# A change to a kernel

A Trainium2 kernel in raw Bass. Each change is traced through the code before it is run; then its result is given, and at the end why.

## The inputs

From the reference program:

~~~python
kernel_name = 'mk_recurrent_d1_jaxref_r8_9c4b99'
~~~

The reference program's inputs, by name, type and shape:

~~~text
L0_attn_u: float32 [2, 1024, 512]
L0_attn_Lambda_ri: float32 [64, 2]
L0_attn_p_ri: float32 [64, 2]
L0_attn_q_ri: float32 [64, 2]
L0_attn_Vc_ri: float32 [64, 64, 2]
L0_attn_Ct_ri: float32 [1, 64, 2]
L0_attn_Bp: float32 [64, 1]
L0_attn_D: float32 [1]
L0_attn_log_step: float32 [1]
L0_ffn_w1: float32 [1376, 512]
L0_ffn_w3: float32 [1376, 512]
L0_ffn_w2: float32 [512, 1376]
L0_ffn_lora_A1: float32 [16, 512]
L0_ffn_lora_B1: float32 [1376, 16]
L0_ffn_lora_A3: float32 [16, 512]
L0_ffn_lora_B3: float32 [1376, 16]
L0_ffn_lora_A2: float32 [16, 1376]
L0_ffn_lora_B2: float32 [512, 16]
~~~

## The kernel

This version passes the check below. Parts that the changes do not touch are left out, as marked.

~~~python
from contextlib import ExitStack
import numpy as np
import concourse.bass as bass
from concourse import mybir
ALU = mybir.AluOpType
ACT = mybir.ActivationFunctionType
F32 = mybir.dt.float32
F32R = mybir.dt.float32r
P = 128
D = 512
HID = 1376
R = 16
LORA_SCALE = 2.0
ROWS = 2048
NS = 64
BLK = 512
NBLK = ROWS // BLK
RT = BLK // P
DC = D // P
HT = (HID + P - 1) // P
EPS = 1e-5
COS, MASK, SIGN, MINUS_HALF, EULER, MINUS_ONE, EPSILON, EYE = 0, 4, 6, 7, 9, 10, 14, 16
MINUS_LOG_STEP, TWO_OVER_STEP, MINUS_RE, MINUS_IM = 0, 1, 2, 3
def hs(j):
    return min(P, HID - j * P)
PAIRED_FROM = 3
def group(t):
    if t < PAIRED_FROM:
        return t, hs(t)
    t0 = t - (t - PAIRED_FROM) % 2
    return t0, hs(t0) + hs(t0 + 1)
def group_end(t):
    return t if t < PAIRED_FROM else group(t)[0] + 1
def part_chunks(t):
    if t < PAIRED_FROM:
        return range(DC)
    h = t - group(t)[0]
    return range(h * DC // 2, (h + 1) * DC // 2)
def part_cols(t):
    return len(part_chunks(t)) * group(t)[1]
LINE = 256
def tile_units(t0):
    return -(-group(t0)[1] * 4 // LINE) * LINE // 4
JOINT = HT - 2
LAST = HID - (HT - 1) * P
APART = P // 2
SHARED = LAST - APART
JOINT_COLS = 2 * group(JOINT)[1]
JOINT_HI = {1: 0, 3: P + LAST}
JOINT_GATE, JOINT_LAST, JOINT_UP = (0, 2 * P + 2 * P), (P, 3 * P + 2 * P), (2 * P, 4 * P + 2 * P)
JOINT_APART = 3 * P
def up_units():
    tail = np.arange(JOINT * P, HID)
    return np.concatenate([np.arange(JOINT * P), tail[P + APART:], tail[:P], tail[P:P + APART]])
def w13_starts():
    at, top = {}, 0
    for t0 in sorted({group(t)[0] for t in range(HT)}):
        if t0 == JOINT:
            at[1, t0] = top
            top += DC * 2 * JOINT_COLS * 4
            continue
        for kind in (1, 3):
            at[kind, t0] = top
            top += 2 * DC * tile_units(t0) * 4
    return at, top
W13_AT, W13_BYTES = w13_starts()
PART_AT = [sum(part_cols(u) for u in range(t)) for t in range(HT)]
ST_COLS = 2 * D + HID
MV_COLS = 2 * HID + D
LORA_COLS = ST_COLS + MV_COLS
A_COL = {1: 0, 3: D, 2: 2 * D}
B_COL = {1: ST_COLS, 3: ST_COLS + HID, 2: ST_COLS + 2 * HID}
FIRST_COLS = {1: 2 * D, 3: 2 * D + 2 * P}
LORA_FIRST = 2 * D + 4 * P
LANES_ST, LANES_MV = ST_COLS * R // P, MV_COLS * R // P
STACK = ((1, 0), (0, 1), (0, 0))
STACK_STEP = P // R
FACTORS_BY_DVE = 832
PLAIN = {1: 1, 3: 1, 2: -1}
A_FIRST = {1: 0, 3: D}
FOLD_FIRST = [(1, 0), (3, 0), (1, 1), (3, 1)]
def folds(place, j):
    if j == 0 or j == HT - 1:
        return []
    if j == 1:
        return {"gate": [(2, 0), (1, 2)], "up": [(3, 2), (1, 3)], "down": [(2, 1)]}[place]
    if j == 2:
        return {"gate": [(1, 4)], "up": [(3, 3), (3, 4)], "down": [(2, 2)]}[place]
    if place == "down":
        return [(2, j)] if j < HT - 2 else [(2, HT - 2), (2, HT - 1)]
    return [(1 if place == "gate" else 3, j + 2)] if j < HT - 2 else []
FOLDS = FOLD_FIRST + [f for j in range(HT) for p in ("gate", "up", "down") for f in folds(p, j)]
FOLD_NO = {f: n for n, f in enumerate(FOLDS)}
POOL_LO = [(1, 3), (3, 3), (3, 4)]
DVE_LO = [f for f in FOLDS if f not in POOL_LO]
NORM_AT_FIRST = {(HT - 1, "up"): (0,), (HT - 1, "down"): (1,), "out": (2, 3)}
SPLIT_AT_FIRST = {(HT - 1, "down"): (0,), "out": (1, 2, 3)}
NORM_AT = {(5, "down"): (0,), (6, "down"): (1,), (7, "down"): (2,), (8, "down"): (3,), "out": ()}
SPLIT_AT = {(6, "down"): (0,), (7, "down"): (1,), (8, "down"): (2,), (9, "down"): (3,), "out": ()}
MOMENTS_AT_FIRST = {(4, "down"): (0,), (5, "down"): (1,), (6, "down"): (2, 3)}
MOMENTS_AT = {(r, "down"): (r,) for r in range(RT)}
RECIPROCAL_AT = [(2, "down"), (3, "down")]
KAPPA_AT, KROW_AT = (5, "gate"), (6, "down")
TOEPLITZ_AT = (9, "up")
def spare_uses():
    uses = [("fold", f) for f in FOLD_FIRST] + [("B",)]
    for j in range(HT):
        for place in ("gate", "up", "down"):
            uses += [("fold", f) for f in folds(place, j)]
            if (j, place) == KAPPA_AT:
                uses.append(("kappa",))
            if (j, place) == KROW_AT:
                uses.append(("krow",))
    return uses
def spare_table():
    table, count = {}, [0, 0]
    for n, use in enumerate(spare_uses()):
        table[use] = (n % 2, count[n % 2])
        count[n % 2] += 1
    for c in (0, 1):
        table["conv", 0, c] = (c, count[c])
    return table
SPARE = spare_table()
def spare(b, use, first):
    if first:
        return SPARE[use]
    bank, n = SPARE["conv", 0, use[2]]
    return bank, n + b
def s4_constants():
    L = D
# ... lines 131 to 139 left out
    powers = np.tile([-0.5, -0.5, np.e, -1.0, -1.0, -1.0, -1.0, EPS, EPS], (P, 1))
# ... lines 141 to 147 left out
def build(nc, x, xT, w1, w3, w2, lora, lora_st, lora_mv, s4_lanes, s4_vc, s4_bp, s4_scalars, trig, lanes, dft, outT):
    ctx = ExitStack()
    with ctx:
        base = (nc.sbuf_base + 63) // 64 * 64
        def at(name, shape, off, dt=F32):
            return nc.alloc_sbuf_tensor_at(name, shape, dt, offset=base + off)
        top = [0]
        def put(name, shape, dt=F32, line=32):
            off = (top[0] + line - 1) // line * line
            top[0] = off + int(np.prod(shape[1:])) * 4
            return at(name, shape, off, dt)
# ... lines 159 to 167 left out
        lst = put("lora_stack", [P, LORA_COLS], F32R)
# ... lines 169 to 190 left out
        lr = at("lora_first", [P, LORA_FIRST], W13_AT[1, 7])
        spread = at("lora_spread", [P, LANES_ST + LANES_MV], W13_AT[3, 3])
        spread_hl = at("lora_spread_split", [P, 2, LANES_ST + LANES_MV], W13_AT[1, 5], F32R)
        s4_tile = 5
        top[0] = w2f_off + s4_tile * 2 * D * 4
# ... lines 196 to 206 left out
        xres = at("xres", [P, half_res + DC * BLK], lora_off)
        gate = at("gate", [P, 2, BLK], lora_off + DC * BLK * 4)
        rows_next = at("rows_next", [P, 2, D], lora_off + (DC + 2) * BLK * 4)
        scale_rows = at("scale_rows", [P, 2, BLK], lora_off + (DC + 4) * BLK * 4)
# ... lines 211 to 213 left out
        k_dram = nc.dram_tensor("k_scratch", [P, P + D], F32, kind="Internal")
        scales_dram = nc.dram_tensor("scales_scratch", [2, BLK], F32, kind="Internal")
        def bank(name):
            return ctx.enter_context(nc.psum_tensor(name, [P, BLK], F32))
        h1, h3 = bank("h1"), bank("h3")
        sp = [bank("spare0"), bank("spare1")]
        f = [bank(f"f{i}") for i in range(DC)]
        conv = [sp[0], sp[1], h3, h1]
        OUT_ORDER, LAST_ORDER = (3, 2, 1, 0), (3, 0, 1, 2)
        HALVES = (slice(0, BLK // 2), slice(BLK // 2, BLK))
        last_halves = (conv[LAST_ORDER[3]], f[LAST_ORDER[0]])
        def sem(name):
            return ctx.enter_context(nc.semaphore(name))
        x_in = [sem(f"x_in{i}") for i in range(RT)]
        rows_in = [sem(f"rows_in{i}") for i in range(2)]
        raw_in = [sem(f"raw_in{i}") for i in range(6)]
        lora_in, const_in = sem("lora_in"), sem("const_in")
        spread_in, stack_in, stack_cleared = sem("spread_in"), sem("stack_in"), sem("stack_cleared")
        s4_in, trig_in, bvec_in, dft_in = sem("s4_in"), sem("trig_in"), sem("bvec_in"), sem("dft_in")
        res0_in, res_in = sem("res0_in"), sem("res_in")
        scale_rows_in, tz_in = sem("scale_rows_in"), sem("tz_in")
        out_done, scales_stored, k_stored = sem("out_done"), sem("scales_stored"), sem("k_stored")
        stats_done, stats_seen, moments_ready = sem("stats_done"), sem("stats_seen"), sem("moments_ready")
        eps_added, rstd_ready, shift_step, shift_ready = map(sem, ("eps_added", "rstd_ready", "shift_step", "shift_ready"))
        first_eps, first_rstd, first_shift = sem("first_eps"), sem("first_rstd"), sem("first_shift")
        half_set, factors_dve, factors_pool = sem("half_set"), sem("factors_dve"), sem("factors_pool")
        xn_ready, xt_turned = sem("xn_ready"), sem("xt_turned")
        scaled, normed = sem("scaled"), sem("normed")
        xhi_done, xlo_done = sem("xhi_done"), sem("xlo_done")
        fold_ready, fold_added, whi_done = sem("fold_ready"), sem("fold_added"), sem("whi_done")
        wlo_done, wlo_pool = sem("wlo_done"), sem("wlo_pool")
        spread_hi, spread_lo = sem("spread_hi"), sem("spread_lo")
        spare_free = [sem("spare_free0"), sem("spare_free1")]
        h1_ready, h3_ready, silu_done, g_done = map(sem, ("h1_ready", "h3_ready", "silu_done", "g_done"))
        ghi_done, glo_done, g_used = map(sem, ("ghi_done", "glo_done", "g_used"))
        shared_moved, apart_moved, ups_added = sem("shared_moved"), sem("apart_moved"), sem("ups_added")
        g_cleared, table_loaded = sem("g_cleared"), sem("table_loaded")
# ... lines 251 to 261 left out
        def joint_lows(j):
            c0, c1 = part_chunks(j)[0], part_chunks(j)[-1] + 1
            n = SHARED + P
            return [(joint[:, c0:c1, JOINT_LAST[1] + LAST:JOINT_LAST[1] + LAST + n], slice(0, n),
                     joint[:, c0:c1, JOINT_HI[3]:JOINT_HI[3] + n]),
                    (joint[:, c0:c1, JOINT_APART + APART:JOINT_APART + P], slice(n, n + APART),
                     joint[:, c0:c1, JOINT_APART:JOINT_APART + APART])]
        def w13_tile(kind, j, hl):
            t0 = group(j)[0]
            if t0 == JOINT:
                s = (JOINT_GATE if kind == 1 else JOINT_UP)[hl]
                return joint[:, :, s:s + P]
            n = DC * tile_units(t0)
            s = W13_AT[kind, t0] // 4 + hl * n
            u = (j - t0) * P
            return w13[:, s:s + n].rearrange("p (c u) -> p c u", c=DC)[:, :, u:u + P]
        def folded(kind, j, hl):
            if kind == 2:
                return w2f[0:hs(j), j, hl, :]
            t0, units = group(j)
            chunks = part_chunks(j)
            if t0 == JOINT:
                s = JOINT_HI[kind] if hl == 0 else JOINT_GATE[1]
                return joint[:, chunks[0]:chunks[-1] + 1, s:s + units]
            n = DC * tile_units(t0)
            s = W13_AT[kind, t0] // 4 + hl * n
            return w13[:, s:s + n].rearrange("p (c u) -> p c u", c=DC)[:, chunks[0]:chunks[-1] + 1, 0:units]
        def raw_slot(kind, j):
            return (kind - 1) * 2 + j % 2
        def raw_tile(kind, j):
            s = raw_slot(kind, j)
            if kind == 2:
                return raw[0:hs(j), s, :]
            return raw[:, s, 0:part_cols(j)].rearrange("p (c u) -> p c u", u=group(j)[1])
        def fold_cols(kind, j):
            return D if kind == 2 else part_cols(j)
        def wait_split(eng, kind, j):
            if (kind, j) in POOL_LO:
                eng.wait_ge(wlo_pool, POOL_LO.index((kind, j)) + 1)
            else:
                eng.wait_ge(wlo_done, DVE_LO.index((kind, j)) + 1)
        def resid(par, c):
            return xres[:, bass.ds(par * half_res + c * BLK, BLK)]
        def gate_last(n):
            return gate[:, n, :] if n < 2 else rows_next[:, n - 2, :]
        def row_tile(b, r):
            if isinstance(b, int) and b < 2:
                return (xn, rows_1)[b][:, r, :]
            return rows_next[:, r % 2, :]
        def wait_residual(eng, b):
            if isinstance(b, int) and b == 0:
                eng.wait_ge(res0_in, 16)
            else:
                eng.wait_ge(res_in, 16 * b)
        def wait_group(eng, kind, j):
            for t in range(group(j)[0], group_end(j) + 1):
                wait_split(eng, kind, t)
        block = ctx.enter_context(nc.Block())
        @block.sync
        def _(sync):
            def load_rows(b, pair):
                src = x[bass.ds(b * BLK, BLK), :].rearrange("(p r) d -> p r d", r=RT)[:, 2 * pair:2 * pair + 2, :]
                if isinstance(b, int) and b < 2:
                    dst = rows_1[:, 2 * pair:2 * pair + 2, :]
                else:
                    sync.wait_ge(stats_done, b * RT + 2 * pair)
                    dst = rows_next[:, :, :]
                sync.dma_start(dst, src).then_inc(rows_in[pair], 16)
            def store_scales(b):
                sync.wait_ge(shift_ready, b * (RT // 2))
                sync.dma_start(scales_dram[:, :].rearrange("k (p r) -> p k r", r=RT), scales[:, :, :]) \
                    .then_inc(scales_stored, 16)
            def spread_scales(b):
                sync.wait_ge(scales_stored, 16 * b)
                row = bass.AP(tensor=scales_dram, offset=0, ap=[[0, P], [BLK, 2], [1, BLK]])
                sync.dma_start(scale_rows[:, :, :], row).then_inc(scale_rows_in, 16)
            def load_raw(kind, j):
                if j >= 2:
                    wait_split(sync, kind, j - 2)
                if kind == 2:
                    src = w2[j * P:j * P + hs(j), :]
                else:
                    src = (w1 if kind == 1 else w3)[:, PART_AT[j]:PART_AT[j] + part_cols(j)]
                s = raw_slot(kind, j)
                dst = raw[0:hs(j), s, :] if kind == 2 else raw[:, s, 0:part_cols(j)]
                sync.dma_start(dst, src).then_inc(raw_in[s], 16)
            def load_residual(b, par):
                dst = xres[:, bass.ds(par * half_res, DC * BLK)].rearrange("p (c r) -> p c r", c=DC)
                src = xT[:, :, bass.ds(b * BLK, BLK)]
                sync.dma_start(dst, src).then_inc(res0_in if isinstance(b, int) and b == 0 else res_in, 16)
            def store(b, par):
                for n, c in enumerate(OUT_ORDER):
                    sync.wait_ge(res_done, b * DC + n + 1)
                    sync.dma_start(outT[c * P:(c + 1) * P, bass.ds(b * BLK, BLK)], resid(par, c)).then_inc(out_done, 16)
            def load_tile(r):
                sync.dma_start(xn[:, r, :], x[r * P:(r + 1) * P, :]).then_inc(x_in[r], 16)
            load_tile(0)
            sync.wait_ge(factors_dve, 1)
            sync.wait_ge(factors_pool, 1)
            sync.dma_start(lr[0:P:STACK_STEP, :], lora).then_inc(lora_in, 16)
            sync.dma_start(lane_c[:, :], lanes).then_inc(const_in, 16)
            load_raw(1, 0)
            load_tile(3)
            load_raw(3, 0)
            sync.dma_start(spread[:, 0:LANES_ST], lora_st).then_inc(spread_in, 16)
            sync.dma_start(spread[:, LANES_ST:LANES_ST + LANES_MV], lora_mv).then_inc(spread_in, 16)
            for kind, j in FOLD_FIRST[2:] + [(2, 0)]:
                load_raw(kind, j)
            sync.dma_start(lane_d[:, :], s4_lanes).then_inc(s4_in, 16)
            sync.dma_start(scal[:, :], s4_scalars.to_broadcast([P, 2])).then_inc(s4_in, 16)
            sync.dma_start(bp_sb[:, :], s4_bp).then_inc(bvec_in, 16)
            sync.dma_start(vc_sb[:, :], s4_vc).then_inc(bvec_in, 16)
            sync.wait_ge(spread_lo, 1)
            sync.wait_ge(stack_cleared, 2)
            for n, (st, mv) in enumerate(STACK):
                for hl, cols, lane_cols in ((st, slice(0, ST_COLS), slice(0, LANES_ST)),
                                            (mv, slice(ST_COLS, LORA_COLS), slice(LANES_ST, LANES_ST + LANES_MV))):
                    sync.dma_start(lst[n:P:STACK_STEP, cols].bitcast(F32).rearrange("r (k c) -> r k c", k=P // R),
                                   spread_hl[:, hl, lane_cols].bitcast(F32)).then_inc(stack_in, 16)
            early = [(1, 2), (3, 2), (1, 3), (2, 1), (3, 3)]
            for kind, j in early[:2]:
                load_raw(kind, j)
            sync.dma_start(trig_sb[:, :, :].rearrange("p a l -> p (a l)"), trig.to_broadcast([P, 2 * D])) \
                .then_inc(trig_in, 16)
            for kind, j in early[2:]:
                load_raw(kind, j)
            sync.dma_start(dft_sb[:, :, :], dft).then_inc(dft_in, 16)
            later = [f_ for f_ in FOLDS[len(FOLD_FIRST):] if f_ not in early + [(2, 0)]]
            for kind, j in later[:6]:
                load_raw(kind, j)
            load_rows(1, 0)
            load_rows(1, 1)
            sync.wait_ge(xt_turned, RT)
            load_residual(1, 1)
            for kind, j in later[6:]:
                load_raw(kind, j)
            store_scales(1)
            sync.wait_ge(fold_ready, len(FOLDS))
            spread_scales(1)
            load_residual(0, 0)
# ... lines 402 to 410 left out
            b, par = NBLK - 1, (NBLK - 1) % 2
            parts = [(c, slice(0, BLK)) for c in LAST_ORDER[:3]] + [(LAST_ORDER[3], cols) for cols in HALVES]
            for i, (c, cols) in enumerate(parts):
                sync.wait_ge(res_done, b * DC + i + 1)
                sync.dma_start(outT[c * P:(c + 1) * P, b * BLK + cols.start:b * BLK + cols.stop], resid(par, c)[:, cols]) \
                    .then_inc(out_done, 16)
            sync.wait_ge(out_done, (NBLK * DC + 1) * 16)
        @block.scalar
        def _(act):
            def fold_hi(kind, j):
                act.wait_ge(fold_added, FOLD_NO[kind, j] + 1)
                if (kind, j) == (1, rows_tile):
                    act.wait_ge(stats_done, 2 * RT)
                nc.scalar.copy(folded(kind, j, 0), raw_tile(kind, j)).then_inc(whi_done, 1)
            def rows_hi(r):
                act.wait_ge(xt_turned, r + 1)
                nc.scalar.copy(xt[:, 0, 0, :, r * P:(r + 1) * P],
                               f[r][:, :].rearrange("p (c u) -> p c u", c=DC)).then_inc(xhi_done, 1)
            def next_hi(b, c, par):
                act.wait_ge(normed, (b - 1) * DC + c + 1)
                nc.scalar.copy(xt[:, par, 0, c, :], xnt[:, par, 1, c, :]).then_inc(xhi_done, 1)
            def hidden(b, j):
                t = b * HT + j
                act.wait_ge(h1_ready, t + 1)
                if not (isinstance(b, int) and t == 0):
                    act.wait_ge(glo_done, t)
                if j == HT - 1:
                    nc.scalar.activation(g[0:LAST, :], h1[0:LAST, :], ACT.Silu).then_inc(silu_done, 1)
                    if not isinstance(b, int) or b > 0:
                        act.wait_ge(g_done, b * HT)
                    nc.scalar.copy(ups[APART:LAST, :], h1[LAST:P, :]).then_inc(shared_moved, 1)
                    return
                nc.scalar.activation(g[:, :], h1[:, :], ACT.Silu).then_inc(silu_done, 1)
            def move_apart(b):
                act.wait_ge(h3_ready, b * HT + HT)
                nc.scalar.copy(ups[0:APART, :], h3[APART:P, :]).then_inc(apart_moved, 1)
            def hidden_hi(b, j):
                t = b * HT + j
                if j == HT - 1:
                    move_apart(b)
                act.wait_ge(g_done, t + 1)
                if j > 0:
                    act.wait_ge(g_used, b * (HT - 1) + j)
                elif not isinstance(b, int) or b > 0:
                    act.wait_ge(f_ready, b * DC)
                nc.scalar.copy(ghl[:, 0, :], g[:, :]).then_inc(ghi_done, 1)
            def rows_norm(r):
                act.wait_ge(first_shift, r + 1)
                nc.scalar.activation(xn[:, r, :], xn[:, r, :], ACT.Identity, bias=scales[:, 1, r:r + 1],
                                     scale=scales[:, 0, r:r + 1]).then_inc(xn_ready, 1)
            def last_gate(b):
                act.wait_ge(res_done, b * DC)
                for n, c in enumerate(LAST_ORDER):
                    act.wait_ge(f_ready, b * DC + n + 1)
                    nc.scalar.activation(gate_last(n), f[c][:, :], ACT.Silu).then_inc(gate_done, 1)
            def out_gate(b):
                for n, c in enumerate(OUT_ORDER):
                    e = b * DC + n
                    act.wait_ge(f_ready, e + 1)
                    if n >= 2 or not isinstance(b, int) or b > 0:
                        act.wait_ge(res_done, e - 1)
                    nc.scalar.activation(gate[:, n % 2, :], f[c][:, :], ACT.Silu).then_inc(gate_done, 1)
            def body(b, par_next, first, last):
                norm_at = NORM_AT_FIRST if first else NORM_AT
                for j in range(HT):
                    for place in ("gate", "up", "down"):
# ... lines 477 to 497 left out
                        if first and (j, place) == KROW_AT:
# ... lines 499 to 503 left out
                            act.sem_inc(spare_free[SPARE[("krow",)][0]], 1)
                        if first and (j, place) == TOEPLITZ_AT:
                            act.wait_ge(tz_in, 16)
                            nc.scalar.copy(tzs[:, 0, :], tz[:, :]).then_inc(tz_hi, 1)
# ... lines 508 to 516 left out
            nc.scalar.activation(g[:, P:P + 1], g[:, 0:1], ACT.Silu).then_inc(table_loaded, 1)
            nc.scalar.copy(lst[:, ST_COLS:LORA_COLS], g[:, 0:1].to_broadcast([P, MV_COLS])).then_inc(stack_cleared, 1)
            rows_norm(0)
            rows_norm(1)
            fold_hi(1, 0)
            rows_hi(0)
            act.wait_ge(spread_in, 32)
            nc.scalar.copy(spread_hl[:, 0, :], spread[:, :]).then_inc(spread_hi, 1)
            rows_norm(2)
            rows_hi(1)
# ... lines 527 to 529 left out
            rows_hi(3)
            fold_hi(1, 1)
            fold_hi(3, 1)
            hidden(0, 0)
            act.wait_ge(b_ready, 1)
            nc.scalar.copy(bvec[:, :], sp[SPARE[("B",)][0]][:, 0:2]).then_inc(b_copied, 1)
            act.wait_ge(b_copied, 1)
            act.sem_inc(spare_free[SPARE[("B",)][0]], 1)
            body(0, 1, True, False)
            with act.Fori(1, NBLK - 1) as b:
                body(b, (b + 1) % 2, False, False)
            body(NBLK - 1, None, False, True)
        @block.vector
        def _(dve):
            def fold_add(kind, j):
                n = FOLD_NO[kind, j]
                bk = SPARE["fold", (kind, j)][0]
                dve.wait_ge(raw_in[raw_slot(kind, j)], 16 * (j // 2 + 1))
                dve.wait_ge(fold_ready, n + 1)
                rt = raw_tile(kind, j)
                low = sp[bk][0:rt.shape[0], 0:fold_cols(kind, j)]
                if kind != 2:
                    low = low.rearrange("p (c u) -> p c u", u=group(j)[1])
                nc.vector.scalar_tensor_tensor(out=rt, in0=low,
                                               scalar=LORA_SCALE, in1=rt, op0=ALU.mult, op1=ALU.add) \
                    .then_inc(fold_added, 1)
                dve.wait_ge(fold_added, n + 1)
                dve.sem_inc(spare_free[bk], 1)
            def fold_lo(kind, j):
                if (kind, j) in POOL_LO:
                    return
                dve.wait_ge(whi_done, FOLD_NO[kind, j] + 1)
                if kind == 3 and j >= JOINT:
                    for part, (low, units, high) in enumerate(joint_lows(j)):
                        ins = nc.vector.tensor_tensor(low, raw_tile(kind, j)[:, :, units], high.bitcast(F32), ALU.subtract)
                    ins.then_inc(wlo_done, 1)
                    return
                nc.vector.tensor_tensor(folded(kind, j, 1), raw_tile(kind, j), folded(kind, j, 0).bitcast(F32),
                                        ALU.subtract).then_inc(wlo_done, 1)
            def rows_moments(b, r):
                i = b * RT + r
                if isinstance(b, int) and b == 0:
                    dve.wait_ge(x_in[r], 16)
                else:
                    dve.wait_ge(rows_in[r // 2], 16 * b)
                nc.vector.bn_stats(stats[:, r % 2, :], row_tile(b, r)).then_inc(stats_done, 1)
                dve.wait_ge(stats_done, i + 1)
                dve.sem_inc(stats_seen, 1)
                nc.vector.bn_aggr(moments[:, r, :], stats[:, r % 2, :]).then_inc(moments_ready, 1)
            def rows_first(r):
                rows_moments(0, r)
                dve.wait_ge(moments_ready, r + 1)
                nc.vector.tensor_scalar(scales[:, 0, r:r + 1], moments[:, r, 1:2], EPS, None, ALU.add).then_inc(first_eps, 1)
            def rows_lo(r):
                dve.wait_ge(xhi_done, r + 1)
                nc.vector.tensor_tensor(xt[:, 0, 1, :, r * P:(r + 1) * P],
                                        f[r][:, :].rearrange("p (c u) -> p c u", c=DC),
                                        xt[:, 0, 0, :, r * P:(r + 1) * P].bitcast(F32),
                                        ALU.subtract).then_inc(xlo_done, 1)
            def next_shift(b, c, par):
                dve.wait_ge(scaled, (b - 1) * DC + c + 1)
                part = xnt[:, par, 1, c, :]
                nc.vector.tensor_tensor(part, part, scale_rows[:, 1, :], ALU.add).then_inc(normed, 1)
            def next_lo(b, c, par):
                dve.wait_ge(xhi_done, b * DC + c + 1)
                nc.vector.tensor_tensor(xt[:, par, 1, c, :], xnt[:, par, 1, c, :],
                                        xt[:, par, 0, c, :].bitcast(F32), ALU.subtract).then_inc(xlo_done, 1)
            def hidden_mul(b, j):
                t = b * HT + j
                dve.wait_ge(silu_done, t + 1)
                dve.wait_ge(h3_ready, t + 1)
                if j == HT - 1:
                    dve.wait_ge(shared_moved, b + 1)
                    dve.wait_ge(apart_moved, b + 1)
                    nc.vector.tensor_tensor(ups[0:APART, :], ups[0:APART, :], h3[0:APART, :], ALU.add).then_inc(ups_added, 1)
                    dve.wait_ge(ups_added, b + 1)
                    nc.vector.tensor_tensor(g[0:LAST, :], g[0:LAST, :], ups[:, :], ALU.mult).then_inc(g_done, 1)
                    return
                nc.vector.tensor_tensor(g[:, :], g[:, :], h3[:, :], ALU.mult).then_inc(g_done, 1)
            def hidden_lo(b, j):
                t = b * HT + j
                dve.wait_ge(ghi_done, t + 1)
                nc.vector.tensor_tensor(ghl[:, 1, :], g[:, :], ghl[:, 0, :].bitcast(F32),
                                        ALU.subtract).then_inc(glo_done, 1)
            def last_sum(b, par):
                steps = [(n, conv[c], slice(0, BLK)) for n, c in enumerate(LAST_ORDER[:3])]
                steps += [(3, out, cols) for out, cols in zip(last_halves, HALVES)]
                wait_residual(dve, b)
                for i, (n, out, cols) in enumerate(steps):
                    part = gate_last(n)[:, cols]
                    dve.wait_ge(gate_done, b * DC + n + 1)
                    dve.wait_ge(conv_ready, b * DC + i + 1)
                    nc.vector.tensor_tensor(part, part, out[:, cols], ALU.mult).then_inc(conv_used, 1)
                    dve.wait_ge(conv_used, b * DC + i + 1)
                    sum_ = resid(par, LAST_ORDER[n])[:, cols]
                    nc.vector.tensor_tensor(sum_, sum_, part, ALU.add).then_inc(res_done, 1)
            def out_sum(b, par):
                for n, c in enumerate(OUT_ORDER):
# ... lines 628 to 687 left out
            dve.wait_ge(spread_hi, 1)
            nc.vector.tensor_tensor(spread_hl[:, 1, :], spread[:, :], spread_hl[:, 0, :].bitcast(F32), ALU.subtract) \
                .then_inc(spread_lo, 1)
            rows_lo(1)
            fold_lo(3, 0)
            rows_lo(2)
            rows_lo(3)
            fold_add(1, 1)
            fold_add(3, 1)
            fold_lo(1, 1)
            fold_lo(3, 1)
            hidden_mul(0, 0)
            body(0, 0, 1, True, False)
            with dve.Fori(1, NBLK - 1) as b:
                body(b, b % 2, (b + 1) % 2, False, False)
            body(NBLK - 1, (NBLK - 1) % 2, None, False, True)
        @block.tensor
        def _(pe):
            def take(b, use, first):
                bk, n = spare(b, use, first)
                if not isinstance(n, int) or n > 0:
                    pe.wait_ge(spare_free[bk], n)
                return sp[bk]
            def fold(kind, j):
                bankt = take(0, ("fold", (kind, j)), True)
                plain = j <= PLAIN[kind]
                a, bc = (A_FIRST[kind], FIRST_COLS[kind]) if plain else (A_COL[kind], B_COL[kind])
                fac = lr if plain else lst
                if (kind, j) == FOLDS[len(FOLD_FIRST)]:
                    pe.wait_ge(stack_in, 2 * len(STACK) * 16)
                if kind == 2:
                    mm = pe.matmul(bankt[0:hs(j), :], fac[:, a + j * P:a + j * P + hs(j)], fac[:, bc:bc + D],
                                   start=True, stop=True)
                else:
                    t0, units = group(j)
                    for n, c in enumerate(part_chunks(j)):
                        mm = pe.matmul(bankt[:, n * units:(n + 1) * units], fac[:, a + c * P:a + (c + 1) * P],
                                       fac[:, bc + t0 * P:bc + t0 * P + units], start=True, stop=True)
                mm.then_inc(fold_ready, 1)
            def turn_rows(r):
                pe.wait_ge(xn_ready, r + 1)
                for c in range(DC):
                    mm = pe.transpose(f[r][:, c * P:(c + 1) * P], xn[:, r, c * P:(c + 1) * P], lane_c[:, EYE:EYE + P])
                mm.then_inc(xt_turned, 1)
            def three(out, w, m, start, stop):
                pe.matmul(out, w[1], m[0], start=start, stop=False)
                pe.matmul(out, w[0], m[1], start=False, stop=False)
                return pe.matmul(out, w[0], m[0], start=False, stop=stop)
            def hidden(b, par, j, kind, out, rows=slice(0, BLK)):
                for c in range(DC):
                    if j == 0 and kind == 1 and not (isinstance(b, int) and b == 0):
                        pe.wait_ge(xlo_done, b * DC + c + 1)
                    mm = three(out[:, rows], [w13_tile(kind, j, hl)[:, c, :] for hl in (0, 1)],
                               [xt[:, par, hl, c, rows] for hl in (0, 1)], c == 0, c == DC - 1)
                return mm
            def hidden_last(b, par):
                for c in range(DC):
                    mm = three(h1[:, :], [joint[:, c, s:s + P] for s in JOINT_LAST],
                               [xt[:, par, hl, c, :] for hl in (0, 1)], c == 0, c == DC - 1)
                mm.then_inc(h1_ready, 1)
            def hidden_apart(b, par):
                for c in range(DC):
                    for hl in (1, 0):
                        mm = pe.matmul(h3[:, :], joint[:, c, JOINT_APART:JOINT_APART + P], xt[:, par, hl, c, :],
                                       start=(c == 0 and hl == 1), stop=(c == DC - 1 and hl == 0))
                mm.then_inc(h3_ready, 1)
            def keep_busy(n):
                for _ in range(n):
                    pe.matmul(h1[:, 0:P], g[:, 0:P], g[:, 0:P], start=True, stop=True)
            def start():
                lo, hi = slice(0, BLK // 2), slice(BLK // 2, BLK)
                pe.wait_ge(g_cleared, 1)
                keep_busy(11)
                pe.wait_ge(lora_in, 16)
                fold(1, 0)
                fold(3, 0)
                pe.wait_ge(const_in, 16)
                turn_rows(0)
                fold(1, 1)
                turn_rows(1)
                fold(3, 1)
                turn_rows(2)
                pe.wait_ge(whi_done, 1)
# ... lines 771 to 782 left out
                hidden(0, 0, 0, 1, h1, hi).then_inc(h1_ready, 1)
                bankt = take(0, ("B",), True)
                pe.wait_ge(bvec_in, 32)
                pe.matmul(bankt[:, 0:2], vc_sb[:, :], bp_sb[:, :], start=True, stop=True).then_inc(b_ready, 1)
                hidden(0, 0, 0, 3, h3, hi).then_inc(h3_ready, 1)
            def down_wait(b, j):
                t = b * HT + j
                pe.wait_ge(ghi_done, t + 1)
                pe.wait_ge(glo_done, t + 1)
                if j == 0 and (not isinstance(b, int) or b > 0):
                    pe.wait_ge(gate_done, b * DC)
            def down_chunk(j, c):
                return three(f[c][:, :], [w2f[:, j, hl, c * P:(c + 1) * P] for hl in (0, 1)],
                             [ghl[:, hl, :] for hl in (0, 1)], j == 0, j == HT - 1)
            def down(b, j):
                down_wait(b, j)
                for c in range(DC):
                    mm = down_chunk(j, c)
                mm.then_inc(g_used, 1)
            def convolve(b, par, c_out, first):
                t = b * HT + HT
                if c_out < 2:
                    out = take(b, ("conv", b, c_out), first)
                else:
                    if c_out == 3:
                        pe.wait_ge(shared_moved, b + 1)
                    pe.wait_ge((g_done, silu_done)[c_out - 2], t)
                    out = conv[c_out]
                for c in range(c_out + 1):
                    k = (c_out - c) * P
                    mm = three(out[:, :], [tzs[:, hl, k:k + P] for hl in (0, 1)],
                               [xt[:, par, hl, c, :] for hl in (0, 1)], c == 0, c == c_out)
                mm.then_inc(conv_ready, 1)
            def convolve_halves(b, par, c_out):
                pe.wait_ge(g_done, b * HT + HT)
                pe.wait_ge(gate_done, b * DC + 1)
                for out, cols in zip(last_halves, HALVES):
                    for c in range(c_out + 1):
                        s = (c_out - c) * P
                        mm = three(out[:, cols], [tzs[:, hl, s:s + P] for hl in (0, 1)],
                                   [xt[:, par, hl, c, cols] for hl in (0, 1)], c == 0, c == c_out)
                    mm.then_inc(conv_ready, 1)
            def extras(j, place):
                for kind, t in folds(place, j):
                    fold(kind, t)
                if (j, place) == KAPPA_AT:
                    bankt = take(0, ("kappa",), True)
                    pe.wait_ge(res_ready, 2)
                    pe.wait_ge(v_ready, 1)
                    for c in range(4):
                        mm = pe.matmul(bankt[:, 8 * c:8 * c + 8], res[:, c * P:(c + 1) * P], vmat[:, :],
                                       start=True, stop=True)
                    mm.then_inc(kappa_ready, 1)
                if (j, place) == KROW_AT:
                    bankt = take(0, ("krow",), True)
                    pe.wait_ge(dft_in, 16)
                    pe.wait_ge(coef_ready, 2)
                    for c in range(4):
                        half = slice(c // 2 * (D // 2), (c // 2 + 1) * (D // 2))
                        mm = pe.matmul(bankt[:, half], coef[:, c:c + 1].to_broadcast([P, P]), dft_sb[:, c, :],
                                       start=(c % 2 == 0), stop=(c % 2 == 1))
                    mm.then_inc(krow_ready, 1)
            def body(b, par, first, last):
                if first:
                    start()
                for j in range(1 if first else 0, HT):
# ... lines 849 to 859 left out
                    if first:
                        extras(j, "gate")
                    if first:
                        wait_group(pe, 3, j)
# ... lines 864 to 871 left out
                    if first:
                        extras(j, "up")
                    if j > 0:
                        if first:
# ... lines 876 to 905 left out
        def _(pool):
            steps = [0]
            def then(ins):
                steps[0] += 1
                ins.then_inc(s4_step, 1)
                pool.wait_ge(s4_step, steps[0])
            def ts(out, a, scalar, op):
                return nc.gpsimd.tensor_scalar(out, a, scalar, None, op)
            def tt(out, a, c, op):
                return nc.gpsimd.tensor_tensor(out, a, c, op)
            def rows_rstd(b, r):
                two, n = slice(r, r + 2), (b - 1) * (RT // 2) + r // 2 + 1
                pool.wait_ge(moments_ready, b * RT + r + 2)
                tt(scales[:, 0, two], moments[:, two, 1], lane_c[:, EPSILON:EPSILON + 2], ALU.add).then_inc(eps_added, 1)
                pool.wait_ge(eps_added, n)
                tt(scales[:, 0, two], scales[:, 0, two], lane_c[:, MINUS_HALF:MINUS_HALF + 2], ALU.pow) \
                    .then_inc(rstd_ready, 1)
                pool.wait_ge(rstd_ready, n)
                tt(scales[:, 1, two], moments[:, two, 0], scales[:, 0, two], ALU.mult).then_inc(shift_step, 1)
                pool.wait_ge(shift_step, n)
                tt(scales[:, 1, two], scales[:, 1, two], lane_c[:, MINUS_ONE:MINUS_ONE + 2], ALU.mult) \
                    .then_inc(shift_ready, 1)
            def next_scale(b, par):
                pool.wait_ge(scale_rows_in, 16 * b)
                pool.wait_ge(res_in, 16 * b)
                for c in range(DC):
                    tt(xnt[:, par, 1, c, :], resid(par, c), scale_rows[:, 0, :], ALU.mult).then_inc(scaled, 1)
# ... lines 933 to 935 left out
            pool.wait_ge(factors_pool, 1)
            nc.gpsimd.memset(lst[:, 0:ST_COLS].bitcast(F32), 0.0).then_inc(stack_cleared, 1)
            nc.gpsimd.memset(half[:, :], -0.5).then_inc(half_set, 1)
            pool.wait_ge(half_set, 1)
            for r in range(RT):
                pool.wait_ge(first_eps, r + 1)
                tt(scales[:, 0, r:r + 1], scales[:, 0, r:r + 1], half[:, :], ALU.pow).then_inc(first_rstd, 1)
                pool.wait_ge(first_rstd, r + 1)
                nc.gpsimd.tensor_scalar(scales[:, 1, r:r + 1], moments[:, r, 0:1], scales[:, 0, r:r + 1], -1.0,
                                        ALU.mult, ALU.mult).then_inc(first_shift, 1)
                pool.wait_ge(first_shift, r + 1)
            pool.wait_ge(const_in, 16)
            def fold_lo(kind, j):
                pool.wait_ge(whi_done, FOLD_NO[kind, j] + 1)
                tt(folded(kind, j, 1), raw_tile(kind, j), folded(kind, j, 0).bitcast(F32), ALU.subtract) \
                    .then_inc(wlo_pool, 1)
                pool.wait_ge(wlo_pool, POOL_LO.index((kind, j)) + 1)
            pool.wait_ge(s4_in, 16 * 2)
            then(ts(small[:, MINUS_LOG_STEP:MINUS_LOG_STEP + 1], scal[:, 1:2], -1.0, ALU.mult))
            then(tt(small[:, TWO_OVER_STEP:TWO_OVER_STEP + 1], lane_c[:, EULER:EULER + 1],
                    small[:, MINUS_LOG_STEP:MINUS_LOG_STEP + 1], ALU.pow))
            then(ts(small[:, TWO_OVER_STEP:TWO_OVER_STEP + 1], small[:, TWO_OVER_STEP:TWO_OVER_STEP + 1], 2.0, ALU.mult))
            then(ts(small[:, MINUS_RE:MINUS_IM + 1], lane_d[:, 0:2], -1.0, ALU.mult))
            pool.sem_inc(small_ready, 1)
            pool.wait_ge(den_ready, 3)
            then(tt(den_im[:, :], den_im[:, :], res[:, :], ALU.add))
            then(tt(mag[:, :], den_re[:, :], den_re[:, :], ALU.mult))
            then(tt(res[:, :], den_im[:, :], den_im[:, :], ALU.mult))
            tt(mag[:, :], mag[:, :], res[:, :], ALU.add).then_inc(mag_ready, 1)
            for kind, j in POOL_LO:
                fold_lo(kind, j)
            then(ts(vtmp[:, 0:1], lane_d[:, 3:4], lane_c[:, SIGN:SIGN + 1], ALU.mult))
            then(ts(vtmp[:, 1:2], lane_d[:, 5:6], lane_c[:, SIGN:SIGN + 1], ALU.mult))
            pool.wait_ge(b_copied, 1)
            v = vmat[:, :].rearrange("p (k r) -> p k r", r=2)
            for ui, (ua, ub) in enumerate([(lane_d[:, 4:5], vtmp[:, 1:2]), (lane_d[:, 2:3], vtmp[:, 0:1])]):
                for wi, (wre, wim) in enumerate([(bvec[:, 0:1], bvec[:, 1:2]), (lane_d[:, 6:7], lane_d[:, 7:8])]):
                    k = 2 * ui + wi
                    then(tt(vtmp[:, 4:5], ua, wre, ALU.mult))
                    then(tt(vtmp[:, 5:6], ub, wim, ALU.mult))
                    then(tt(v[:, k, 0:1], vtmp[:, 4:5], vtmp[:, 5:6], ALU.add))
                    then(tt(vtmp[:, 6:7], ua, wim, ALU.mult))
                    then(tt(vtmp[:, 7:8], ub, wre, ALU.mult))
                    then(tt(v[:, k, 1:2], vtmp[:, 6:7], vtmp[:, 7:8], ALU.subtract))
            ts(vmat[:, :], vmat[:, :], lane_c[:, SIGN:SIGN + 1], ALU.mult).then_inc(v_ready, 1)
            pool.wait_ge(v_ready, 1)
            pool.wait_ge(inv_ready, len(RECIPROCAL_AT))
            tt(res[0:NS, :], den_re[0:NS, :], mag[0:NS, :], ALU.mult).then_inc(res_ready, 1)
            pool.wait_ge(res_ready, 1)
# ... lines 985 to 989 left out
            q = [cplx[:, i, :] for i in range(12)]
            def cmul(re, im, a, c, t0, t1):
                then(tt(t0, a[0], c[0], ALU.mult))
                then(tt(t1, a[1], c[1], ALU.mult))
                then(tt(re, t0, t1, ALU.subtract))
                then(tt(t0, a[0], c[1], ALU.mult))
                then(tt(t1, a[1], c[0], ALU.mult))
                then(tt(im, t0, t1, ALU.add))
            cmul(q[2], q[3], k01, k10, q[0], q[1])
            then(tt(q[2], q[2], cosl, ALU.mult))
            then(tt(q[3], q[3], cosl, ALU.mult))
            then(tt(q[4], k11[0], cosl, ALU.mult))
            then(ts(q[4], q[4], 1.0, ALU.add))
            then(tt(q[5], k11[1], cosl, ALU.mult))
            then(tt(q[6], q[4], q[4], ALU.mult))
            then(tt(q[7], q[5], q[5], ALU.mult))
            then(tt(q[6], q[6], q[7], ALU.add))
            then(tt(q[6], q[6], lane_c[:, MINUS_ONE:MINUS_ONE + 4], ALU.pow))
            then(tt(q[4], q[4], q[6], ALU.mult))
# ... lines 1009 to 1016 left out
            tt(coef[:, 0:2], q[8][:, 0:2], q[0][:, 0:2], ALU.subtract).then_inc(coef_ready, 1)
            tt(coef[:, 2:4], q[1][:, 0:2], q[9][:, 2:4], ALU.add).then_inc(coef_ready, 1)
            then(nc.gpsimd.memset(krow[:, 0:P], 0.0))
            pool.wait_ge(krow_copied, 1)
            then(tt(krow[:, P:P + D // 2], even_odd[:, 0, :], even_odd[:, 1, :], ALU.add))
            then(tt(krow[:, P + D - 1:P + D // 2 - 1:-1], even_odd[:, 0, :], even_odd[:, 1, :], ALU.subtract))
            tt(krow[:, P:P + 1], krow[:, P:P + 1], scal[:, 0:1], ALU.add).then_inc(krow_done, 1)
            pool.wait_ge(krow_done, 1)
            pool.dma_start(k_dram[:, :], krow[:, :]).then_inc(k_stored, 16)
# ... lines 1026 to 1034 left out
            pool.wait_ge(shift_ready, RT // 2)
            nc.gpsimd.memset(w2f[hs(HT - 1):P, HT - 1, :, :].bitcast(F32), 0.0).then_inc(pads_cleared, 1)
            pool.wait_ge(pads_cleared, 1)
            pool.wait_ge(wlo_done, len(DVE_LO))
            next_scale(1, 1)
            with pool.Fori(1, NBLK - 1) as b:
# ... lines 1041 to 1044 left out
def kernel(L0_attn_u, L0_attn_Lambda_ri, L0_attn_p_ri, L0_attn_q_ri, L0_attn_Vc_ri, L0_attn_Ct_ri, L0_attn_Bp,
# ... lines 1046 to 1052 left out
    def turned_tiles(w):
        wt = _np.asarray(w).T.reshape(DC, P, HID)
        parts = [wt[part_chunks(t)[0]:part_chunks(t)[-1] + 1, :, group(t)[0] * P:group(t)[0] * P + group(t)[1]]
                 for t in range(HT)]
        return _np.concatenate([p_.transpose(1, 0, 2).reshape(P, -1) for p_ in parts], axis=1)
# ... lines 1058 to 1072 left out
    up = up_units()
# ... lines 1074 to 1087 left out
    args = [nc.dram_tensor(f"{k}_dram", a.shape, _mybir.dt.from_np(a.dtype), kind="ExternalInput").ap()
            for k, a in arrays.items()]
    args.append(nc.dram_tensor("outT_dram", (D, ROWS), F32, kind="ExternalOutput").ap())
# ... lines 1091 to 1094 left out
~~~

## The check

Each version is built for the chip and then run in the instruction-level simulator with its race detector on. The run must end, and the outputs must be finite and agree with the reference within bounds. A version can fail by a data race, a semaphore race, a deadlock, NaN or inf, wrong values, a read of memory that it has not written, or a refusal by the build. The simulator fills memory that was never written with NaN and refuses most reads of bytes that still belong to an earlier tile.

## Change 1, to the kernel above

~~~diff
--- before.py
+++ after.py
@@ -75,6 +75,8 @@
 LANES_ST, LANES_MV = ST_COLS * R // P, MV_COLS * R // P
 STACK = ((1, 0), (0, 1), (0, 0))
 STACK_STEP = P // R
+HALF_STEP = STACK_STEP // 2
+LOWER, UPPER = slice(0, P // 2), slice(P // 2, P)
 FACTORS_BY_DVE = 832
 PLAIN = {1: 1, 3: 1, 2: -1}
 A_FIRST = {1: 0, 3: D}
@@ -85,12 +87,19 @@
     if j == 1:
         return {"gate": [(2, 0), (1, 2)], "up": [(3, 2), (1, 3)], "down": [(2, 1)]}[place]
     if j == 2:
-        return {"gate": [(1, 4)], "up": [(3, 3), (3, 4)], "down": [(2, 2)]}[place]
+        return {"gate": [(1, 4), (3, 3)], "up": [(3, 4), (2, 2)], "down": []}[place]
     if place == "down":
         return [(2, j)] if j < HT - 2 else [(2, HT - 2), (2, HT - 1)]
-    return [(1 if place == "gate" else 3, j + 2)] if j < HT - 2 else []
+    return [(1, j + 2), (3, j + 2)] if place == "gate" and j < HT - 2 else []
 FOLDS = FOLD_FIRST + [f for j in range(HT) for p in ("gate", "up", "down") for f in folds(p, j)]
 FOLD_NO = {f: n for n, f in enumerate(FOLDS)}
+BEFORE_COPY = folds("gate", 1)
+PAIRS = [folds("up", 1), folds("gate", 2), folds("up", 2)] + [folds("gate", j) for j in range(3, HT - 2)] + [folds("down", HT - 2)]
+PAIRED = [f for pair in PAIRS for f in pair]
+def pair_of(kind, j):
+    return next((pair for pair in PAIRS if (kind, j) in pair), [(kind, j)])
+def fold_scale(kind, j):
+    return LORA_SCALE if j <= PLAIN[kind] or (kind, j) in BEFORE_COPY + PAIRED else LORA_SCALE / 2
 POOL_LO = [(1, 3), (3, 3), (3, 4)]
 DVE_LO = [f for f in FOLDS if f not in POOL_LO]
 NORM_AT_FIRST = {(HT - 1, "up"): (0,), (HT - 1, "down"): (1,), "out": (2, 3)}
@@ -229,6 +238,7 @@
         raw_in = [sem(f"raw_in{i}") for i in range(6)]
         lora_in, const_in = sem("lora_in"), sem("const_in")
         spread_in, stack_in, stack_cleared = sem("spread_in"), sem("stack_in"), sem("stack_cleared")
+        copy_in = sem("copy_in")
         s4_in, trig_in, bvec_in, dft_in = sem("s4_in"), sem("trig_in"), sem("bvec_in"), sem("dft_in")
         res0_in, res_in = sem("res0_in"), sem("res_in")
         scale_rows_in, tz_in = sem("scale_rows_in"), sem("tz_in")
@@ -376,7 +386,7 @@
             for n, (st, mv) in enumerate(STACK):
                 for hl, cols, lane_cols in ((st, slice(0, ST_COLS), slice(0, LANES_ST)),
                                             (mv, slice(ST_COLS, LORA_COLS), slice(LANES_ST, LANES_ST + LANES_MV))):
-                    sync.dma_start(lst[n:P:STACK_STEP, cols].bitcast(F32).rearrange("r (k c) -> r k c", k=P // R),
+                    sync.dma_start(lst[n:P // 2:HALF_STEP, cols].bitcast(F32).rearrange("r (k c) -> r k c", k=P // R),
                                    spread_hl[:, hl, lane_cols].bitcast(F32)).then_inc(stack_in, 16)
             early = [(1, 2), (3, 2), (1, 3), (2, 1), (3, 3)]
             for kind, j in early[:2]:
@@ -545,13 +555,13 @@
                 n = FOLD_NO[kind, j]
                 bk = SPARE["fold", (kind, j)][0]
                 dve.wait_ge(raw_in[raw_slot(kind, j)], 16 * (j // 2 + 1))
-                dve.wait_ge(fold_ready, n + 1)
+                dve.wait_ge(fold_ready, max(FOLD_NO[f_] for f_ in pair_of(kind, j)) + 1)
                 rt = raw_tile(kind, j)
                 low = sp[bk][0:rt.shape[0], 0:fold_cols(kind, j)]
                 if kind != 2:
                     low = low.rearrange("p (c u) -> p c u", u=group(j)[1])
                 nc.vector.scalar_tensor_tensor(out=rt, in0=low,
-                                               scalar=LORA_SCALE, in1=rt, op0=ALU.mult, op1=ALU.add) \
+                                               scalar=fold_scale(kind, j), in1=rt, op0=ALU.mult, op1=ALU.add) \
                     .then_inc(fold_added, 1)
                 dve.wait_ge(fold_added, n + 1)
                 dve.sem_inc(spare_free[bk], 1)
@@ -708,22 +718,37 @@
                 if not isinstance(n, int) or n > 0:
                     pe.wait_ge(spare_free[bk], n)
                 return sp[bk]
-            def fold(kind, j):
-                bankt = take(0, ("fold", (kind, j)), True)
+            def fold_parts(kind, j):
+                return 1 if kind == 2 else len(part_chunks(j))
+            def fold_part(bankt, kind, j, n, rows):
                 plain = j <= PLAIN[kind]
                 a, bc = (A_FIRST[kind], FIRST_COLS[kind]) if plain else (A_COL[kind], B_COL[kind])
                 fac = lr if plain else lst
-                if (kind, j) == FOLDS[len(FOLD_FIRST)]:
+                if kind == 2:
+                    return pe.matmul(bankt[0:hs(j), :], fac[rows, a + j * P:a + j * P + hs(j)], fac[rows, bc:bc + D],
+                                     start=True, stop=True)
+                t0, units = group(j)
+                c = part_chunks(j)[n]
+                return pe.matmul(bankt[:, n * units:(n + 1) * units], fac[rows, a + c * P:a + (c + 1) * P],
+                                 fac[rows, bc + t0 * P:bc + t0 * P + units], start=True, stop=True)
+            def fold(kind, j):
+                bankt = take(0, ("fold", (kind, j)), True)
+                if (kind, j) == BEFORE_COPY[0]:
                     pe.wait_ge(stack_in, 2 * len(STACK) * 16)
-                if kind == 2:
-                    mm = pe.matmul(bankt[0:hs(j), :], fac[:, a + j * P:a + j * P + hs(j)], fac[:, bc:bc + D],
-                                   start=True, stop=True)
-                else:
-                    t0, units = group(j)
-                    for n, c in enumerate(part_chunks(j)):
-                        mm = pe.matmul(bankt[:, n * units:(n + 1) * units], fac[:, a + c * P:a + (c + 1) * P],
-                                       fac[:, bc + t0 * P:bc + t0 * P + units], start=True, stop=True)
+                for n in range(fold_parts(kind, j)):
+                    mm = fold_part(bankt, kind, j, n, LOWER if (kind, j) in BEFORE_COPY else slice(0, P))
                 mm.then_inc(fold_ready, 1)
+            def fold_pair(one, other):
+                if one == PAIRED[0]:
+                    pe.wait_ge(copy_in, 2 * len(STACK) * 16)
+                banks = [take(0, ("fold", f_), True) for f_ in (one, other)]
+                parts = [fold_parts(*f_) for f_ in (one, other)]
+                for n in range(max(parts)):
+                    for f_, bankt, count, rows in zip((one, other), banks, parts, (LOWER, UPPER)):
+                        if n < count:
+                            mm = fold_part(bankt, *f_, n, rows)
+                        if n == count - 1:
+                            mm.then_inc(fold_ready, 1)
             def turn_rows(r):
                 pe.wait_ge(xn_ready, r + 1)
                 for c in range(DC):
@@ -823,8 +848,11 @@
                                    [xt[:, par, hl, c, cols] for hl in (0, 1)], c == 0, c == c_out)
                     mm.then_inc(conv_ready, 1)
             def extras(j, place):
-                for kind, t in folds(place, j):
-                    fold(kind, t)
+                if folds(place, j) in PAIRS:
+                    fold_pair(*folds(place, j))
+                else:
+                    for kind, t in folds(place, j):
+                        fold(kind, t)
                 if (j, place) == KAPPA_AT:
                     bankt = take(0, ("kappa",), True)
                     pe.wait_ge(res_ready, 2)
@@ -957,6 +985,13 @@
             then(ts(small[:, TWO_OVER_STEP:TWO_OVER_STEP + 1], small[:, TWO_OVER_STEP:TWO_OVER_STEP + 1], 2.0, ALU.mult))
             then(ts(small[:, MINUS_RE:MINUS_IM + 1], lane_d[:, 0:2], -1.0, ALU.mult))
             pool.sem_inc(small_ready, 1)
+            pool.wait_ge(spread_lo, 1)
+            pool.wait_ge(stack_cleared, 2)
+            for n, (st, mv) in enumerate(STACK):
+                for hl, cols, lane_cols in ((st, slice(0, ST_COLS), slice(0, LANES_ST)),
+                                            (mv, slice(ST_COLS, LORA_COLS), slice(LANES_ST, LANES_ST + LANES_MV))):
+                    pool.dma_start(lst[P // 2 + n:P:HALF_STEP, cols].bitcast(F32).rearrange("r (k c) -> r k c", k=P // R),
+                                   spread_hl[:, hl, lane_cols].bitcast(F32)).then_inc(copy_in, 16)
             pool.wait_ge(den_ready, 3)
             then(tt(den_im[:, :], den_im[:, :], res[:, :], ALU.add))
             then(tt(mag[:, :], den_re[:, :], den_re[:, :], ALU.mult))
~~~

### Trace

1. The diff, hunk by hunk.
 - Constants: `HALF_STEP` = 4, `LOWER` = rows 0-63, `UPPER` = rows 64-127.
 - `folds`: (3,3) moves to gate 2, (2,2) to up 2, and (3,j+2) to gate j for j = 3..8. New are `BEFORE_COPY`, `PAIRS`, `PAIRED`, `pair_of` and `fold_scale`. `SPARE` is rebuilt from the new `folds`.
 - Semaphore `copy_in` is added.
 - The sync stack DMAs write `lst[n:P // 2:HALF_STEP, cols]`.
 - `fold_add` waits on the larger number of its pair and multiplies by `fold_scale`.
 - PE `fold` is split into parts. `fold_pair` interleaves LOWER and UPPER matmuls over two spare banks, and `extras` chooses between the two.
 - Pool gains two waits and six DMAs into rows 64-127 of `lst`.

2. Fold order. HT = 11. The old FOLDS after the first four: (2,0),(1,2),(3,2),(1,3),(2,1),(1,4),(3,3),(3,4),(2,2),(1,5),(3,5),(2,3)... up to (1,10),(3,10),(2,8),(2,9),(2,10). The new lists concatenate to the same sequence. `FOLD_NO`, `DVE_LO`, the sync `later` order and the `wait_split` counts are therefore unchanged.

3. Do the stacked rows hold the right products? For n = 0 the lower write covers rows 0,4..60, which is 16 rows; n = 2 covers 2,6..62. The upper write for n = 2 covers 66,70..126, again 16. Stationary and moving columns use the same n in each STACK term, so each half holds one complete set of three terms. Rows 3 mod 4 must be zero: Pool's memset covers columns 0..2399 and ACT's copy the rest, over all 128 partitions. Both writers of rows 64-127 are ordered by `pool.wait_ge(stack_cleared, 2)`. No NaN row remains.

4. Scales. (2,0) and (1,2) use LOWER alone: one copy, factor 2. Paired folds use one half each: factor 2. Plain folds use `lr`, whose write at `STACK_STEP` is untouched: factor 2. The rest are (2,1) and (2,3)..(2,8), over all 128 rows: two copies, factor 1. (2,1) runs after (2,0), which waited `stack_in`, and after the pair at up 1, which waited `copy_in`: both copies. Products agree everywhere.

5. Is `lst` ready on time? PE's first stacked fold is (2,0), which equals `BEFORE_COPY[0]` and waits `stack_in` for 2*3*16 = 96, while six sync DMAs give 96. The first pair is (3,2),(1,3) and waits `copy_in` for 96 from six Pool DMAs. While the upper DMAs are in flight, (2,0) and (1,2) read only rows 0-63, so nothing overlaps.

6. Source of the Pool DMAs. `spread_hl` is written by ACT (`spread_hi`) and then by DVE, which waits `spread_hi` before raising `spread_lo`. `pool.wait_ge(spread_lo, 1)` covers both. Its bytes lie at `W13_AT[1, 5]`: 2*708*4 = 5664 of that tile's 8192. Could `fold_hi(1, 5)` overwrite them while a Pool DMA reads? ACT waits `fold_added` for (1,5); DVE waits that fold's `fold_ready`; PE issues it after the `copy_in` wait. The chain closes the reuse. The reuse of `lst` by block 0's residual follows `fold_ready` at `len(FOLDS)`, hence follows the copies too.

7. Legality of the DMAs. They move F32 to F32 with no cast and no transpose, with the partition in dim 0 of each side and element counts 16*8*300 = 128*300. The Trainium skill's DMA page allows plain copies from GpSimd and asks for a wait on the full multiple of 16 before dependent use; 96 of 96 is that wait. Each is a small set of 1200- or 1632-byte runs.

8. Spare banks. Uses alternate by index: (3,2) is 7 on bank 1 and (1,3) is 8 on bank 0; (1,4),(3,3) are 10,11; (3,4),(2,2) are 12,13; (1,5),(3,5) are 14,15; (1,7),(3,7) are 20,21 with kappa at 22 on bank 0. No use splits a pair, so the members, consecutive, always have different banks. This matters because the Trainium skill's PSUM page says different row tiles must not write one bank at once. Each bank's n-th use waits n releases, so earlier readers are finished. The conv entries keep their counts.

9. `fold_ready` inside a pair. For (3,2),(1,3) the parts are 4 and 2: n = 0 and 1 issue both, (1,3) increments at n = 1, and (3,2) at n = 3. A wait on n+1 for (3,2) would be met early by (1,3). `max(...)+1` makes both adds wait for both increments, which repairs this. Equal-part pairs such as (1,5),(3,5) increment one, then other. For (3,4),(2,2), with parts 2 and 1, (2,2) increments first and the same maximum covers it. The Trainium skill's TensorE page states that matmuls complete in program order, across row tiles as well.

10. Accumulation and operands. Each fold matmul starts and stops by itself on disjoint columns, so clearing the bank's bits loses nothing. UPPER starts at partition 64 in both operands and spans 64, a permitted row tile. M is 128, or 96 for (2,10); outputs reach at most 512 fp32, one bank.

11. Does anything wait in a circle? Pool's new waits need `spread_lo`, early on DVE, and ACT's clear. Neither needs PE at up 1. Pool's preceding `s4_in` loads come before sync's stack waits. A pair at gate j needs the release of (2,j-1) and of the use before it, both folded earlier on PE. DVE's add of (3,j+2) needs its raw load after the split of (3,j): (3,5) waits Pool's split of (3,3), folded at gate 2, and (3,10) waits DVE's split of (3,8), folded at gate 6. Pair (2,9),(2,10): the add of (2,9) needs both matmuls, not raw (2,10). No printed cycle.

12. Kappa now follows (3,7), so its bank 0 waits for the release of (1,7) instead of (2,4). If an omitted reader of kappa stood before `fold_add(1, 7)` on DVE, that would be circular; `spare_uses` puts folds before kappa, but the reader is not printed. The ACT and DVE bodies, partly left out, must also follow `folds(place, j)` for the moved entries.

13. Joint tile. (3,9) is folded earlier, at gate 7. Its hi at columns 224-447 and the gate's hi at 0-223 are disjoint, as are the gate's lo at 512-735 and the up lows at 736-895. The apart low lands at 448-511, beyond both hi ranges. No order between them is needed there.

14. Weighing: no printed line gives a fault. The riskiest new access is the upper half of `lst` read by PE, closed by `pe.wait_ge(copy_in, 2 * len(STACK) * 16)`; next is the pair's reordered increment, closed by the maximum in `fold_add`. What remains is the moved folds in unprinted bodies. The forecast is a pass.

Verdict before the run: it passes the check (chance of passing: 82 in 100).

### Result

The version passed the check. It also gave the right result on a Trainium2 chip.

## Why change 1 passed

A near version failed with a data race:

~~~text
PsumBankConflict: PSUM bank conflict (core 0): PE WRITE(spare1) and the earlier PE WRITE(spare1) both use PSUM bank 3, partitions 0-31, and nothing orders them: the earlier instruction is PE instruction #105 and engine PE is only synchronized with PE instructions through #79. PSUM collision: two Tensor Engine matmuls from different row tiles (stationary operands at SBUF partitions 0 and 64, tiling mode 64x128) write the same PSUM bank quadrant (partitions 0-127 and 0-127) without ordering. The PE array runs different row tiles of one tiling mode concurrently; on trn2 this is NRT error 1004 (PSUM_COLLISION) at 4 or more fp32 columns per matmul and silently wrong sums at 1-2 columns.
[cut]
~~~

From that version to this one (the hunks that bear on the fault; 6 others are left out):

~~~diff
--- before.py
+++ after.py
@@ -86,10 +88,17 @@
         return {"gate": [(2, 0), (1, 2)], "up": [(3, 2), (1, 3)], "down": [(2, 1)]}[place]
     if j == 2:
-        return {"gate": [(1, 4)], "up": [(3, 3), (3, 4)], "down": [(2, 2)]}[place]
+        return {"gate": [(1, 4), (3, 3)], "up": [(3, 4), (2, 2)], "down": []}[place]
     if place == "down":
         return [(2, j)] if j < HT - 2 else [(2, HT - 2), (2, HT - 1)]
-    return [(1 if place == "gate" else 3, j + 2)] if j < HT - 2 else []
+    return [(1, j + 2), (3, j + 2)] if place == "gate" and j < HT - 2 else []
 FOLDS = FOLD_FIRST + [f for j in range(HT) for p in ("gate", "up", "down") for f in folds(p, j)]
 FOLD_NO = {f: n for n, f in enumerate(FOLDS)}
+BEFORE_COPY = folds("gate", 1)
+PAIRS = [folds("up", 1), folds("gate", 2), folds("up", 2)] + [folds("gate", j) for j in range(3, HT - 2)] + [folds("down", HT - 2)]
+PAIRED = [f for pair in PAIRS for f in pair]
+def pair_of(kind, j):
+    return next((pair for pair in PAIRS if (kind, j) in pair), [(kind, j)])
+def fold_scale(kind, j):
+    return LORA_SCALE if j <= PLAIN[kind] or (kind, j) in BEFORE_COPY + PAIRED else LORA_SCALE / 2
 POOL_LO = [(1, 3), (3, 3), (3, 4)]
 DVE_LO = [f for f in FOLDS if f not in POOL_LO]
@@ -709,22 +719,35 @@
                     pe.wait_ge(spare_free[bk], n)
                 return sp[bk]
-            def fold(kind, j):
-                bankt = take(0, ("fold", (kind, j)), True)
+            def fold_parts(kind, j):
+                return 1 if kind == 2 else len(part_chunks(j))
+            def fold_part(bankt, kind, j, n, rows):
                 plain = j <= PLAIN[kind]
                 a, bc = (A_FIRST[kind], FIRST_COLS[kind]) if plain else (A_COL[kind], B_COL[kind])
                 fac = lr if plain else lst
-                if (kind, j) == FOLDS[len(FOLD_FIRST)]:
+                if kind == 2:
+                    return pe.matmul(bankt[0:hs(j), :], fac[rows, a + j * P:a + j * P + hs(j)], fac[rows, bc:bc + D],
+                                     start=True, stop=True)
+                t0, units = group(j)
+                c = part_chunks(j)[n]
+                return pe.matmul(bankt[:, n * units:(n + 1) * units], fac[rows, a + c * P:a + (c + 1) * P],
+                                 fac[rows, bc + t0 * P:bc + t0 * P + units], start=True, stop=True)
+            def fold(kind, j):
+                bankt = take(0, ("fold", (kind, j)), True)
+                if (kind, j) == BEFORE_COPY[0]:
                     pe.wait_ge(stack_in, 2 * len(STACK) * 16)
-                if kind == 2:
-                    for h in (0, 1):
-                        z = slice(64 * h, 64 * h + 64)
-                        mm = pe.matmul(bankt[0:hs(j), :], fac[z, a + j * P:a + j * P + hs(j)], fac[z, bc:bc + D],
-                                   start=(h == 0), stop=(h == 1))
-                else:
-                    t0, units = group(j)
-                    for n, c in enumerate(part_chunks(j)):
-                        mm = pe.matmul(bankt[:, n * units:(n + 1) * units], fac[:, a + c * P:a + (c + 1) * P],
-                                       fac[:, bc + t0 * P:bc + t0 * P + units], start=True, stop=True)
+                for n in range(fold_parts(kind, j)):
+                    mm = fold_part(bankt, kind, j, n, LOWER if (kind, j) in BEFORE_COPY else slice(0, P))
                 mm.then_inc(fold_ready, 1)
+            def fold_pair(one, other):
+                if one == PAIRED[0]:
+                    pe.wait_ge(copy_in, 2 * len(STACK) * 16)
+                banks = [take(0, ("fold", f_), True) for f_ in (one, other)]
+                parts = [fold_parts(*f_) for f_ in (one, other)]
+                for n in range(max(parts)):
+                    for f_, bankt, count, rows in zip((one, other), banks, parts, (LOWER, UPPER)):
+                        if n < count:
+                            mm = fold_part(bankt, *f_, n, rows)
+                        if n == count - 1:
+                            mm.then_inc(fold_ready, 1)
             def turn_rows(r):
                 pe.wait_ge(xn_ready, r + 1)
@@ -826,6 +849,9 @@
                     mm.then_inc(conv_ready, 1)
             def extras(j, place):
-                for kind, t in folds(place, j):
-                    fold(kind, t)
+                if folds(place, j) in PAIRS:
+                    fold_pair(*folds(place, j))
+                else:
+                    for kind, t in folds(place, j):
+                        fold(kind, t)
                 if (j, place) == KAPPA_AT:
                     bankt = take(0, ("kappa",), True)
~~~

The place most easily broken is the pair of 64-row folds. `LOWER` and `UPPER` put their stationary operands at partitions 0 and 64, so they are different row tiles. The Trainium skill's PSUM page says that different row tiles may not write one bank at the same time and that software must order them.

`banks = [take(0, ("fold", f_), True) for f_ in (one, other)]` takes a bank for each member. `table[use] = (n % 2, count[n % 2])` alternates the banks, and the members are consecutive in `spare_uses()`; for example (3,2) is use 7 and (1,3) use 8. The earlier use of a bank must be released before its next one, through `pe.wait_ge(spare_free[bk], n)`. Every unpaired fold stays in one row tile, `LOWER` or all 128 rows.

The near version shows what this prevents. Its `for h in (0, 1):` sent rows 0-63 and then 64-127 of one kind-2 fold into the same `bankt`, `start=(h == 0), stop=(h == 1)`, with no wait between. The message reports stationary operands at partitions 0 and 64, both writing `spare1`. The likely pair is (2,0), use 5 and hence `spare1`, writing 128 partitions; the message names no fold. Queue order alone did not count as an order there. The message and the page agree on the rule.

The trace in hindsight. The forecast was right. Step 8 decided it: it found that members of a pair always take different banks and that different row tiles must not write one bank at once. Step 9's early increment and its closure by the maximum hold.

Step 11 is false at "needs the release of (2,j-1) and of the use before it, both folded earlier on PE". At gate 7, (1,9) and (3,9) are uses 28 and 29, so they need uses 26 and 27: (2,6) and krow, the use after it. At gate 6 the use before (2,5) is kappa, 22. Neither krow nor kappa is a fold.

Step 12 rested on the unprinted reader of kappa and on left-out bodies; the passing run settles that doubt about a cycle.

To carry over. When a matmul is split or paired over row tiles of the PE array, list the PSUM bank and partitions of each tile's output and check that no two row tiles of one tiling mode write the same PSUM bank quadrant without a wait or an explicit drain between them, even when they are issued on one queue.
